# A change to a kernel

A Trainium2 kernel in Tile. Each change is traced through the code before it is run; then its result is given, and at the end why.

## The inputs

From the reference program:

~~~python
kernel_name = 'mk_gnn_preln_d1_gnn_r8_42dbf4'
_drawn_inputs = setup_inputs
def setup_inputs(seed: int=0):
    np.random.seed(seed)
    _w = jnp.asarray
    def _rec_inputs():
        import jax
        import jax.numpy as jnp
        _gk = jax.random.key(seed)
        x = -0.0003713 + 1 * jax.random.normal(jax.random.fold_in(_gk, 1), (12500, 128), jnp.float32)
        src = jax.random.randint(jax.random.fold_in(_gk, 2), (200000,), 0, 12500, jnp.int32)
        dst = jax.random.randint(jax.random.fold_in(_gk, 3), (200000,), 0, 12500, jnp.int32)
        _o = jnp.argsort(dst, stable=True)
        src = src[_o]
        dst = dst[_o]
        edge_weight = jax.random.uniform(jax.random.fold_in(_gk, 12), (200000,), jnp.float32, 0.0, 0.999999)
        return (x, src, dst, edge_weight)
    x, src, dst, edge_weight = _rec_inputs()
    def _L0_gnn_setup():
        import jax
        import jax.numpy as jnp
        import numpy as np
        N = 12500
        D = 128
        M = 200000
        TOPK = 16
        DECAY_LAMBDA = 1.0
        key = jax.random.key(seed)
        ks = jax.random.split(key, 7)
        scale = 1.0 / np.sqrt(D)
        return {'node_feats': jax.random.normal(ks[0], (N, D), jnp.float32), 'edge_index': jax.random.randint(ks[1], (2, M), 0, N, dtype=jnp.int64), 'edge_dt': jax.random.uniform(ks[2], (M,), jnp.float32), 'W_self': jax.random.normal(ks[3], (D, D), jnp.float32) * scale, 'W_msg': jax.random.normal(ks[4], (D, D), jnp.float32) * scale, 'W_Q': jax.random.normal(ks[5], (D, D), jnp.float32) * scale, 'W_K': jax.random.normal(ks[6], (D, D), jnp.float32) * scale}
    _L0_gnn_all = _L0_gnn_setup()
    _L0_gnn_in = {k: v for k, v in _L0_gnn_all.items() if k in ('W_self', 'W_msg', 'W_Q', 'W_K')}
    del _L0_gnn_all
    return {'x': x, 'src': src, 'dst': dst, 'edge_weight': edge_weight, 'L0_gnn_W_self': _L0_gnn_in['W_self'], 'L0_gnn_W_msg': _L0_gnn_in['W_msg'], 'L0_gnn_W_Q': _L0_gnn_in['W_Q'], 'L0_gnn_W_K': _L0_gnn_in['W_K']}
def setup_inputs(seed=0):
    import zlib
    import numpy as np
    out = dict(_drawn_inputs(seed))
    spreads = {}
    factors = {}
    for name, (base, spread) in spreads.items():
        noise = np.random.default_rng([zlib.crc32(name.encode()), seed]).standard_normal(out[name].shape)
        drawn = base * np.exp(spread * noise) if base else spread * noise
        out[name] = jnp.asarray(drawn.astype(out[name].dtype))
    for name, factor in factors.items():
        out[name] = (out[name] * factor).astype(out[name].dtype)
    return out
~~~

## The kernel

This version passes the check below. Parts that the changes do not touch are left out, as marked.

~~~python
import math
from contextlib import ExitStack
import concourse.bass as bass
import concourse.tile as tile
from concourse import mybir
from concourse.bass import ds
from concourse.masks import make_identity
from concourse._compat import with_exitstack
F32 = mybir.dt.float32
BF16 = mybir.dt.bfloat16
I32 = mybir.dt.int32
U32 = mybir.dt.uint32
U8 = mybir.dt.uint8
AF = mybir.ActivationFunctionType
OP = mybir.AluOpType
AX = mybir.AxisListType
SP = mybir.EngineType.SP
ACT = mybir.EngineType.Activation
PSUM = bass.MemoryType.PSUM
P = 128
TOPK = 16
EPS = 1e-5
NEG = -(2.0 ** 120)
FLOOR = -(2.0 ** 119)
GC = 12
NQ = 4
QC = GC // NQ
QN = P // NQ
SQ = 32
HALO = 64
QE = QC * P
HW = QE + HALO
WB = -(-HW // P)
CPR = 14
GPR = 2
MID = QN // 2 - 1
BIG = 2.0 ** 110
CUT = -(2.0 ** 75)
LOW = -(2.0 ** 126)
LEAST, MOST = 2.0 ** -30, 4.0
RAW = 6
XRUN = 5
HB = 9
QB = 4
LATE = 11
FIRST_OFF, FIRST_COLS = 15, 11
ACT_COLS = (0, 0, 0, 0, 0)
DVE_COLS = (0, 0, 0, 0, 0, 0, 0)
TABLE_AT = 105440
SG = 2
AHEAD = 6
BN = 512
BT = BN // P
REACH = 64
MQ = REACH + QN // 2
MA = 2 * REACH + QN
def largest_divisor(n, most):
    return max(d for d in range(1, most + 1) if n % d == 0)
def bc(ap, n):
    return ap.unsqueeze(2).to_broadcast([ap.shape[0], ap.shape[1], n])
def upper(ap):
    return ap.bitcast(BF16).rearrange("p (n two) -> p n two", two=2)[:, :, 1]
# ... lines 63 to 75 left out
):
    nc = tc.nc
    N, D = x.shape
    (M,) = src.shape
    assert D == P and N >= BN and M < 1 << 24
    NT = -(-N // P)
    LAST = N - (NT - 1) * P
    CH = -(-M // P)
    G = -(-CH // GC)
    U = NQ * G
    NL = N * QE // M
    assert NL * M == N * QE
    NB = -(-N // BN)
    assert (CH - GC * (G - 1)) % QC == 0
    UV = -(-M // QE)
    RW = CPR * P
    RR = -(-CH // CPR)
    RF = M // RW
    REM = M - RF * RW
    assert RR <= P and RF > 1 and (REM == 0 or REM >= P)
    CW = max(GC * (G + 1), RR * CPR)
    DW = GPR * GC * P
    DR = -(-G // GPR)
    DL = HALO + DW + P
    DF = M // DW
    DK = DF if M > DF * DW else DF - 1
    NW = GPR * NQ
    assert DR <= P and DK > 1 and DK * DW + P <= M and DK == DR - 1
    RG, FG = 4, 2
    assert DR * GPR % RG == 0
    const = ctx.enter_context(tc.tile_pool(name="const", bufs=1))
    dram = ctx.enter_context(tc.tile_pool(name="dram", bufs=1, space=bass.MemoryType.DRAM))
    psum = ctx.enter_context(tc.tile_pool(name="psum", bufs=1, space=PSUM))
    h_tab = dram.tile([N, D], F32, name="h_tab")
    m_rows = dram.tile([DR * GPR, NQ * 2 * HW], BF16, name="m_rows")
    h_edges = dram.tile([M, D], F32, name="h_edges")
    d_tab = dram.tile([RR * RW], F32, name="d_tab")
    a_tab = dram.tile([RR * RW], I32, name="a_tab")
    def bank(tag, bufs):
        return psum.tile([P, 512], F32, tag=tag, bufs=bufs, name=tag)
    ident = const.tile([P, P], F32, name="ident")
    ones = const.tile([P, 1], F32, name="ones")
    nvec = const.tile([P, 1], F32, name="nvec")
    nmod = const.tile([P, 1], F32, name="nmod")
    apart = const.tile([2 * NQ + 1, P], BF16, name="apart")
    rels = [const.tile([2 * NQ + 1, RG * HW], BF16, name=f"rels{i}") for i in range(2)]
    qh = [const.tile([P, NQ * QN], F32, name=f"qh{i}") for i in range(QB)]
    wt = [const.tile([P, WB * P], F32, name=f"wt{i}") for i in range(2)]
    wT = [const.tile([P, WB * P], F32, name=f"wT{i}") for i in range(2)]
    acc = [psum.tile([P, 2, P], F32, name=f"acc{k}") for k in range(2)]
    a_qk = const.tile([P, P], F32, name="a_qk")
    wselfT = const.tile([P, P], F32, name="wselfT")
    wmsgT = const.tile([P, P], F32, name="wmsgT")
    idx_all = const.tile([P, CW], I32, name="idx_all")
    row_i = const.tile([1, U], I32, name="row_i")
    any_i = const.tile([1, 1], I32, name="any_i")
    uns = const.tile([1, 1], F32, name="uns")
    rows_pool = ctx.enter_context(tc.tile_pool(name="rows", bufs=1))
    own = [min(GC, CH - GC * g) for g in range(G)]
    per_pass = sum(ACT_COLS) + sum(DVE_COLS)
    off = [0] * G
    for n, g in enumerate(range(FIRST_OFF, G - LATE)):
        off[g] = (n + 1) * per_pass // P - n * per_pass // P
        assert own[g] == GC and off[g] < QC
    in_turn = [(g, k) for g in range(G) for k in range(P * off[g])]
    begins = {g: FIRST_COLS + n // per_pass for n, (g, k) in enumerate(in_turn) if k == 0}
    for n, (g, k) in enumerate(in_turn):
        assert FIRST_COLS + n // per_pass <= g - 3
    T = [{} for _ in range(G)]
    def gather(g, j0, j1, index, table=h_tab):
        if j0 == 0:
            T[g]["hs"] = rows_pool.tile([P, GC, D], F32, name="hs", bufs=HB)
        for j in range(j0, j1):
            d = nc.gpsimd.indirect_dma_start(
                out=T[g]["hs"][:, j, :], out_offset=None, in_=table[0:N, :],
                in_offset=bass.IndirectOffsetOnAxis(ap=index(j), axis=0))
        return d
    AT_ONCE = 32
    SYNC = mybir.DependencyInfo(mybir.DependencyClass.Sync, mybir.DependencyReason.DATA)
    pe = {}
    def gathers_begun(gs, table, after=None):
        for g in gs:
            d = gather(g, 0, 1, lambda j: idx_all[:, GC * g + j:GC * g + j + 1], table)
            if after is not None:
                tc.add_manual_dep(d.ins, after.ins.name, SYNC, reason="behind a step of x's norms")
            gather(g, 1, own[g], lambda j: idx_all[:, GC * g + j:GC * g + j + 1], table)
    def mm(*args, **how):
        pe["last"] = nc.tensor.matmul(*args, **how)
    def turn(*args):
        pe["last"] = nc.tensor.transpose(*args)
    def gather_next(g):
        gather(g, 0, own[g] - off[g], lambda j: idx_all[:, GC * g + j:GC * g + j + 1])
    def row_stats(pool, rows, n, name, between=lambda: None):
        st = pool.tile([rows.shape[0], n, 6], F32, bufs=1, name=f"st{name}")
# ... lines 170 to 174 left out
        sm = pool.tile([rows.shape[0], n], F32, bufs=1, name=f"sm{name}")
        dm = pool.tile([rows.shape[0], n], F32, bufs=1, name=f"dm{name}")
        rs = pool.tile([rows.shape[0], n], F32, bufs=1, name=f"rs{name}")
# ... lines 178 to 186 left out
    def normed(rows, n0, n1, rs, sm):
        if n0 == 0:
            nc.vector.reciprocal(rs, rs)
            nc.vector.scalar_tensor_tensor(sm, sm, -0.5, rs, op0=OP.mult, op1=OP.mult)
        for t in range(n0, n1):
            norms.append(nc.scalar.activation(rows[:, t, :], rows[:, t, :], AF.Relu, bias=sm[:, t:t + 1],
                                              scale=rs[:, t:t + 1]))
    def raw_stats(g):
        T[g]["raw"] = row_stats(rows_pool, T[g]["hs"], own[g], f"r{g % 2}")
    def raw_normed(g):
        normed(T[g]["hs"], 0, own[g], *T[g]["raw"])
    B = [{} for _ in range(NB)]
    tiles_of = lambda b: -(-(min(N, BN * (b + 1)) - BN * b) // P)
    def block_loaded(into, table, b):
        n = min(N, BN * (b + 1)) - BN * b
        full = n // P
        if full:
            nc.sync.dma_start(into[:, 0:full, :],
                              table[BN * b:BN * b + P * full, :].rearrange("(t p) d -> p t d", p=P))
        if n > P * full:
            nc.sync.dma_start(into[0:n - P * full, full, :], table[BN * b + P * full:BN * b + n, :])
    def load_h(b, table=h_tab):
        B[b]["hb"] = hb = rows_pool.tile([P, BT, D], F32, name="hb", bufs=2)
        if BN * (b + 1) > N:
            nc.vector.memset(hb, 0.0)
        block_loaded(hb, table, b)
    later = []
    order = ctx.enter_context(ExitStack())
    order.enter_context(tc.manual_schedule())
    HP = largest_divisor(N, P)
    HT = N // HP
    sizes, left = [], HT
    for n in (5, 10, 20, 25, 25, 15):
        sizes.append(min(n, left))
        left -= sizes[-1]
    sizes = [n for n in sizes + [left] if n]
    cuts = [(a, b) for a, b in ((0, HP - HP % 16), (HP - HP % 16, HP)) if a < b]
    by_part = lambda a: a[0:N, :].rearrange("(p t) d -> p t d", t=HT)
    with tc.tile_pool(name="edges", bufs=1) as ep, ExitStack() as stage:
        prep = stage.enter_context(tc.tile_pool(name="prep", bufs=1))
        src_r = ep.tile([RR, RW], I32, name="src_r")
        dst_r = ep.tile([DR, DL], I32, name="dst_r")
        ew_r = ep.tile([RR, RW], F32, name="ew_r")
        m_r = ep.tile([DR, NW, 2, HW], BF16, name="m_r")
        b_i = ep.tile([1, U], I32, name="b_i")
        bad = ep.tile([P, 4], F32, name="bad")
        row = ep.tile([1, 2, U + 1], F32, name="row")
        line = ep.tile([1, UV], F32, name="line")
        ws = [ep.tile([P, P], F32, name=f"w{k}_sb") for k in range(4)]
        def sixteens(a, b):
            m = b - (b - a) % 16
            return [(p, q) for p, q in ((a, m), (m, b)) if p < q]
        def load_rows(t, a):
            for p0, p1 in sixteens(0, RF):
                nc.sync.dma_start(t[p0:p1, 0:RW], a[p0 * RW:p1 * RW].rearrange("(p c) -> p c", c=RW))
            if REM:
                nc.sync.dma_start(t[RF:RF + 1, 0:REM], a[RF * RW:M].rearrange("(p c) -> p c", p=1))
                nc.sync.dma_start(t[RF:RF + 1, REM:RW], a[0:RW - REM].rearrange("(p c) -> p c", p=1))
        def to_columns(rows, lo, put):
            for j0 in range(0, CPR, 4):
                j1 = min(j0 + 4, CPR)
                pt = bank("t", 2)
                for j in range(j0, j1):
                    nc.tensor.transpose(pt[:, (j - j0) * RR:(j - j0 + 1) * RR],
                                        rows[:, lo + j * P:lo + (j + 1) * P], ident[0:RR, 0:RR])
                put(lambda t: t[:, j0:j1, :],
                    pt[:, 0:(j1 - j0) * RR].rearrange("e (j p) -> e j p", p=RR))
        first_i = ep.tile([P, AHEAD], I32, name="first_i")
# ... lines 255 to 264 left out
        def load_dst():
            nc.sync.dma_start(dst_r[0:1, HALO:DL], dst[0:DW + P].rearrange("(p c) -> p c", p=1))
            for p0, p1 in sixteens(1, DK):
                nc.sync.dma_start(dst_r[p0:p1, :],
                                  bass.AP(dst.tensor, dst.offset + p0 * DW - HALO, [[DW, p1 - p0], [1, DL]]))
            nc.sync.dma_start(dst_r[DK:DK + 1, 0:HALO + M - DK * DW],
                              dst[DK * DW - HALO:M].rearrange("(p c) -> p c", p=1))
        xs, t = [], 0
        for i, n in enumerate(sizes):
            xg = prep.tile([HP, n, D], F32, name=f"xg{i}")
# ... lines 275 to 301 left out
        def finish(i):
            t0, n, xg = xs[i]
            normed(xg, 0, n, *stat[i])
            for a, b in cuts:
                nc.sync.dma_start(by_part(h_tab)[a:b, t0:t0 + n, :], xg[a:b])
            for node, g in pace.items():
                if t0 <= node < t0 + n:
                    gathers_begun((g,), x, norms[node])
        pace = {5: 1, 35: 2, 68: 3, 92: 4}
        first, count = row[:, 0, 0:U], row[:, 1, 0:U]
        side = ep.tile([P, NQ + 1], F32, name="side")
        lane = ep.tile([P, NQ], F32, name="lane")
        form = ep.tile([P, 2 * NQ + 1], F32, name="form")
        dst_f = dst_r.bitcast(F32)
        near = m_r[:, :, 0, :]
        def lanes_made():
# ... lines 318 to 327 left out
            mid = ep.tile([P, 1], F32, name="mid")
# ... lines 329 to 333 left out
        def firsts_made():
            nc.vector.tensor_scalar(row[:, 0, 1:UV], b_i[:, 1:UV], 1.0, None, op0=OP.add)
            nc.vector.tensor_sub(count, row[:, 0, 1:U + 1], first)
            nc.vector.tensor_copy(row_i, first)
            nc.vector.tensor_sub(line, row[:, 0, 0:UV], line)
        def nears_begun():
            gathers_begun((5,), x, nc.scalar.copy(dst_f, dst_r))
            for w in range(NW):
                c = HALO + QE * w
                nc.vector.tensor_scalar(near[:, w, :], dst_f[:, c:c + HW], dst_f[:, c - 1:c], float(MID + 1),
                                        op0=OP.subtract, op1=OP.subtract)
        def nears_made():
            nc.vector.tensor_scalar(near, near, -float(MID + 1), float(MID + 1), op0=OP.max, op1=OP.min)
        ahead = {1: lanes_made, 2: firsts_made}
        def between(i):
            if i in ahead:
                ahead[i]()
            finish(i)
        for i in range(len(xs)):
            if i + 1 < len(xs):
                stat[i + 1] = row_stats(prep, xs[i + 1][2], sizes[i + 1], f"x{i + 1}", lambda: between(i))
            else:
                raw_stats(0)
                finish(i)
        block0 = row_stats(rows_pool, B[0]["hb"], BT, "b0")
        raw_stats(1)
        nears_begun()
# ... lines 361 to 372 left out
        nc.scalar.copy(apart, pb[0:2 * NQ + 1, 0:P])
        normed(B[0]["hb"], 0, BT, *block0)
        raw_normed(1)
        fade = nc.scalar.activation(ew_r[:, 0:RW], ew_r[:, 0:RW], AF.Exp, scale=-1.0)
# ... lines 377 to 384 left out
        FP = 512
        fell = ep.tile([DR, DW // FP], F32, name="fell")
        drops = ep.tile([DR, DW], BF16, name="drops")
# ... lines 388 to 393 left out
        spill = ep.tile([DR, NW], F32, name="spill")
        ends_at = lambda c: dst_f[:, c:c + DW - QE + 1:QE]
        c = HALO + QE
        nc.vector.tensor_tensor(spill, ends_at(c - 1), ends_at(c + HALO), op=OP.is_equal)
        nc.vector.tensor_reduce(bad[0:DR, 2:3], spill, axis=AX.X, op=OP.add)
        nc.vector.tensor_reduce(bad[0:DR, 1:2], fell, axis=AX.X, op=OP.add)
        ends = ep.tile([RR, 2], F32, name="ends")
        nc.vector.tensor_reduce(ends[:, 0:1], ew_r[:, 0:RW], axis=AX.X, op=OP.min)
        nc.vector.tensor_reduce(ends[:, 1:2], ew_r[:, 0:RW], axis=AX.X, op=OP.max)
        nc.vector.tensor_scalar(ends[:, 0:1], ends[:, 0:1], LEAST, None, op0=OP.is_lt)
        nc.vector.tensor_scalar(ends[:, 1:2], ends[:, 1:2], MOST, None, op0=OP.is_gt)
        nc.vector.tensor_add(bad[0:RR, 0:1], ends[:, 0:1], ends[:, 1:2])
        flags = ep.tile([1, 4], F32, name="flags")
# ... lines 407 to 412 left out
        badc = rows_pool.tile([P, 4], F32, name="badc")
        nc.vector.tensor_copy(badc, bad)
    def all_checked():
        pb = bank("t", 2)
        nc.tensor.matmul(pb[0:1, 0:4], lhsT=ones, rhs=badc, start=True, stop=True)
        total = rows_pool.tile([1, 1], F32, name="total")
        nc.vector.tensor_reduce(total, pb[0:1, 0:4], axis=AX.X, op=OP.add)
        nc.vector.tensor_scalar(any_i, total, 1.0, None, op0=OP.min)
        nc.vector.tensor_scalar(uns, pb[0:1, 1:2], 1.0, None, op0=OP.min)
    later += [all_checked]
    def to_out(pool, po, hT_cols, agg, rden, x_t):
        agn = pool.tile([P, D], F32, name="agn")
        nc.scalar.activation(agn, agg, AF.Copy, scale=rden)
        nc.tensor.transpose(po[:, 0:P], agn, ident)
        aggT = pool.tile([P, P], F32, name="aggT")
        nc.scalar.copy(aggT, po[:, 0:P])
        nc.tensor.matmul(po[:, P:2 * P], lhsT=hT_cols, rhs=wselfT, start=True, stop=False)
        nc.tensor.matmul(po[:, P:2 * P], lhsT=aggT, rhs=wmsgT, start=False, stop=True)
        o = pool.tile([P, D], F32, name="o")
        nc.vector.scalar_tensor_tensor(o, po[:, P:2 * P], 0.0, x_t, op0=OP.max, op1=OP.add)
        return o
    def softmax_rest(pool, v16):
        top = pool.tile([P, 1], F32, name="top")
        nc.vector.tensor_scalar(top, v16[:, 0:1], FLOOR, None, op0=OP.max)
        nm = pool.tile([P, 1], F32, name="nm")
        nc.vector.tensor_scalar(nm, top, -1.0, None, op0=OP.mult)
        e16 = pool.tile([P, TOPK], F32, name="e16")
        den = pool.tile([P, 1], F32, name="den")
        nc.scalar.activation(e16, v16, AF.Exp, bias=nm, accum_out=den)
        rden = pool.tile([P, 1], F32, name="rden")
        nc.vector.tensor_scalar(rden, den, 0.25, None, op0=OP.max)
        nc.vector.reciprocal(rden, rden)
        return top, e16, rden
    with tc.tile_pool(name="win", bufs=2) as win:
        starts = {}
        table = win.tile([P, NB * BN], F32, name="table", bufs=1)
        def behind(d, product):
            if product is not None:
                tc.add_manual_dep(d.ins, product.ins.name, SYNC, reason="behind the last of some products")
        def starts_known(g):
            n = min(SG, G - g)
            valid = min(NQ * n, UV - NQ * g)
            _, found = nc.values_load_multi_w_load_instructions(
                row_i[0:1, NQ * g:NQ * g + valid], engines=[ACT], min_val=0, max_val=N,
                skip_runtime_bounds_check_because="nodes' numbers")
            for k, st in enumerate(found):
                starts[NQ * g + k] = st
        def at_window(u, base, cols):
            st = nc.s_assert_within(starts[u] - base, 0, cols - QN, skip_runtime_bounds_check_because="told by line")
            return ds(st, QN)
        windows = lambda g: own[g] // QC
        def h_turned(b):
            B[b]["ph"] = po = bank("o", 2)
            for t in range(tiles_of(b)):
                turn(po[:, t * P:(t + 1) * P], B[b]["hb"][:, t, :], ident)
        def h_out(b, by=None):
            n = tiles_of(b) * P
            B[b]["hT"] = table[:, BN * b:BN * b + BN]
            (by or nc.scalar.copy)(B[b]["hT"][:, 0:n], B[b]["ph"][:, 0:n])
        def q_made(b):
            n = tiles_of(b) * P
            B[b]["pq"] = po = bank("o", 2)
            mm(po[:, 0:n], lhsT=a_qk, rhs=B[b]["hT"][:, 0:n], start=True, stop=True)
        def q_window(b):
            if "q" not in B[b]:
                B[b]["q"] = win.tile([P, MQ + BN + MQ], F32, name="qw", bufs=4)
            return B[b]["q"]
        def q_out(b):
            n = tiles_of(b) * P
            po = B[b]["pq"]
            nc.scalar.copy(q_window(b)[:, MQ:MQ + n], po[:, 0:n])
            if b:
                nc.scalar.copy(q_window(b - 1)[:, MQ + BN:], po[:, 0:MQ])
            if b + 1 < NB:
                nc.scalar.copy(q_window(b + 1)[:, 0:MQ], po[:, BN - MQ:BN])
        def placed(g):
            if g % SG == 0:
                starts_known(g)
            for h in range(windows(g)):
                u = NQ * g + h
                b = (NL * u + QN // 2) // BN
                d = nc.scalar.copy(qh[g % QB][:, QN * h:QN * (h + 1)],
                                   B[b]["q"][:, at_window(u, BN * b - MQ, MQ + BN + MQ)])
                if h == 0 and g >= QB:
                    behind(d, T[g - QB]["scored"])
            T[g]["placed"] = d
        def load_faded(g0):
            into = win.tile([P, FG, HW], F32, name="faded")
            n = min(FG, G - g0)
            for g in range(g0, g0 + n):
                T[g]["faded"] = into[:, g - g0, :]
            whole = [k for k in range(n) if windows(g0 + k) == NQ]
            for k in [k for k in range(n) if k not in whole]:
                g = g0 + k
                nc.sync.dma_start(into[0:QN * windows(g), k, :],
                                  bass.AP(d_tab.tensor, d_tab.offset + GC * P * g, [[QE, windows(g)], [0, QN], [1, HW]]))
                nc.sync.dma_start(into[QN * windows(g):, k, :],
                                  bass.AP(d_tab.tensor, d_tab.offset + GC * P * g, [[0, P - QN * windows(g)], [1, HW]]))
            for h in range(NQ if whole else 0):
                nc.sync.dma_start(into[QN * h:QN * (h + 1), 0:len(whole), :],
                                  bass.AP(d_tab.tensor, d_tab.offset + GC * P * g0 + QE * h,
                                          [[0, QN], [GC * P, len(whole)], [1, HW]]))
        def load_rels(g):
            if g % RG == 0:
                d = nc.sync.dma_start(rels[g // RG % 2][0:2 * NQ, :].rearrange("k (g c) -> k g c", g=RG),
                                  m_rows[g:g + RG, :].rearrange("g (k c) -> k g c", k=2 * NQ))
                if g >= 2 * RG:
                    behind(d, T[g - RG - 1]["scored"])
            if g % FG == 0:
                load_faded(g)
        def numbers_loaded(g):
            T[g]["numbers"] = t = win.tile([1, P * off[g]], I32, name="numbers", bufs=3)
            T[g]["cols"] = win.tile([P, P * off[g]], F32, name="cols", bufs=5)
            e = (GC * (g + 1) - off[g]) * P
            nc.sync.dma_start(t, a_tab[e:e + P * off[g]].rearrange("(o p) -> o p", o=1))
        def at_byte(st):
            return nc.s_assert_within(st - TABLE_AT, 0, 4 * (N - 1),
                                      skip_runtime_bounds_check_because="four times a node's number")
        class Stream:
            def __init__(self, engine, copy, first, ns):
                self.engine, self.copy, self.first, self.ns = engine, copy, first, ns
                self.known = []
            def begin(self, i):
                n = (i - FIRST_COLS) * per_pass + self.first
                self.left = in_turn[n:n + sum(self.ns)] if n >= 0 else []
            def know(self, slot):
                mine, self.left = self.left[:self.ns[slot]], self.left[self.ns[slot]:]
                for g in sorted({g for g, k in mine}):
                    ks = [k for h, k in mine if h == g]
                    _, found = nc.values_load_multi_w_load_instructions(
                        T[g]["numbers"][0:1, ks[0]:ks[-1] + 1], engines=[self.engine], min_val=TABLE_AT,
                        max_val=TABLE_AT + 4 * (N - 1), skip_runtime_bounds_check_because="made of nodes' numbers")
                    self.known += [(g, k, st) for k, st in zip(ks, found)]
            def take(self, n=None):
                mine = self.known[:n]
                self.known = self.known[len(mine):]
                for g, k, st in mine:
                    self.copy(T[g]["cols"].bitcast(U8)[:, 4 * k:4 * k + 4], table.bitcast(U8)[:, ds(at_byte(st), 4)])
            def both(self, slot):
                self.know(slot)
                self.take()
        on_act = Stream(ACT, nc.scalar.copy, 0, ACT_COLS)
        on_dve = Stream(mybir.EngineType.DVE, nc.vector.tensor_copy, sum(ACT_COLS), DVE_COLS)
        def turned_begun(g):
            if "hdT" not in T[g]:
                T[g]["hdT"] = win.tile([P, GC * P], F32, name="hdT", bufs=3)
                if g == G - 1:
                    assert own[g] < GC
                    nc.vector.memset(T[g]["hdT"][:, own[g] * P:own[g] * P + HALO], 0.0)
        def edges_by_turns(g, c, m=4, by=None):
            gathered = own[g] - off[g]
            n = min(m, gathered - c)
            columned = off[g] and c + m >= own[g]
            if n > 0:
                turned_begun(g)
                pt = bank("t", 2)
                for j in range(n):
                    turn(pt[:, j * P:(j + 1) * P], T[g]["hs"][:, c + j, :], ident)
                if columned:
                    for j in range(off[g]):
                        turn(pt[:, (n + j) * P:(n + j + 1) * P], T[g]["cols"][:, j * P:(j + 1) * P], ident)
                out = by or (nc.vector.tensor_copy if c == 0 else nc.scalar.copy)
                T[g]["turned"] = out(T[g]["hdT"][:, c * P:(c + n) * P], pt[:, 0:n * P])
                if c == 0:
                    T[g]["first"] = T[g]["turned"]
                if columned:
                    T[g]["rows"] = win.tile([P, P * off[g]], F32, name="rows", bufs=4)
                    nc.vector.tensor_copy(T[g]["rows"], pt[:, n * P:(n + off[g]) * P])
                if g == 1 and c + n == GC:
                    gathers_begun((RAW + 2,), h_tab, T[g]["turned"])
        def pieces(g, h):
            a, b = QE * h, QE * (h + 1)
            cut = P * (own[g] - off[g])
            if b < P * own[g] or g == G - 1:
                out = [(0, T[g]["hdT"][:, a:b + HALO])]
            elif off[g]:
                out = [(0, T[g]["hdT"][:, a:cut])] if a < cut else []
                out += [(cut - a, T[g]["cols"]), (QE, T[g + 1]["hdT"][:, 0:HALO])]
            else:
                out = [(0, T[g]["hdT"][:, a:b]), (QE, T[g + 1]["hdT"][:, 0:HALO])]
            return out
        def scores(g, *hs):
# ... lines 595 to 597 left out
            for h in hs:
                if h == 0:
                    mm(ps[:, 0:HW], lhsT=apart, rhs=rels[g // RG % 2][:, HW * (g % RG):HW * (g % RG + 1)],
                       start=True, stop=True)
                    for what in ("placed", "turned"):
                        behind(pe["last"], T[g].get(what))
                    if NQ - 1 in hs and g + 1 < G:
                        behind(pe["last"], T[g + 1].get("first"))
                if h < windows(g):
                    for c, these in pieces(g, h):
                        mm(ps[QN * h:QN * (h + 1), c:c + these.shape[1]], lhsT=qh[g % QB][:, QN * h:QN * (h + 1)],
                           rhs=these, start=False, stop=True, skip_group_check=True)
                    T[g]["scored"] = pe["last"]
        def searched(g):
            best_begun(g)
            first_out(g)
            exps(g)
            second(g)
            second_out(g)
            weights(g)
            one_over_sum(g)
        def best_begun(g, stream=None):
            T[g]["s"] = s = win.tile([P, HW], F32, name="s", bufs=1)
            T[g]["v16"] = v16 = win.tile([P, TOPK], F32, name="v16")
            T[g]["nm"] = nm = win.tile([P, 1], F32, name="nm")
            nc.vector.tensor_tensor(s, T[g]["ps"][:, 0:HW], T[g]["faded"], op=OP.mult)
            if stream:
                stream.both(0)
            nc.vector.max(v16[:, 0:8], s)
            if stream:
                stream.both(1)
            nc.vector.tensor_scalar(nm, v16[:, 0:1], CUT, -1.0, op0=OP.max, op1=OP.mult)
        def first_out(g):
            T[g]["rest"] = rest = win.tile([P, HW], F32, name="rest", bufs=1)
            nc.vector.match_replace(rest, T[g]["v16"][:, 0:8], T[g]["s"], LOW)
        def second(g):
            nc.vector.max(T[g]["v16"][:, 8:16], T[g]["rest"])
        def second_out(g):
            nc.vector.match_replace(T[g]["rest"], T[g]["v16"][:, 8:16], T[g]["rest"], LOW)
        def exps(g):
            ps = T[g]["ps"][:, 0:HW]
            nc.scalar.activation(ps, T[g]["s"], AF.Exp, bias=T[g]["nm"])
        def weights(g):
            T[g]["den"] = den = win.tile([P, 1], F32, name="den")
            nc.vector.scalar_tensor_tensor(wt[g % 2][:, 0:HW], T[g]["rest"], LOW, T[g]["ps"][:, 0:HW],
                                           op0=OP.is_equal, op1=OP.mult, accum_out=den)
        def one_over_sum(g):
            T[g]["rden"] = rden = win.tile([P, 1], F32, name="rden", bufs=8)
            nc.vector.tensor_scalar(rden, T[g]["den"], 0.25, None, op0=OP.max)
            nc.vector.reciprocal(rden, rden)
        def weights_turned(g):
            T[g]["pw"] = pw = bank("t", 2)
            for k in range(WB):
                turn(pw[:, k * P:(k + 1) * P], wt[g % 2][:, k * P:(k + 1) * P], ident)
        def weights_out(g):
            of = lambda t, order: t.rearrange(f"p ({order} n) -> p k q n", n=QN, k=WB)
            nc.scalar.copy(of(wT[g % 2], "q k"), of(T[g]["pw"], "k q"))
        def sums(g):
# ... lines 656 to 660 left out
            parts += [(h, k) for k in range(QC + 1) for h in range(n)
                      if k < full[h] and not (h in shared and k == QC) and not (h - 1 in shared and k == 0)]
            for i, (h, k) in enumerate(parts):
                j = QC * h + k
                rows = T[g]["hs"][:, j, :] if j < own[g] else T[g + 1]["hs"][:, 0, :]
                if own[g] - off[g] <= j < own[g]:
                    at = D * (j - (own[g] - off[g]))
                    rows = T[g]["rows"][:, at:at + D]
                wide = 2 if i < len(shared) else 1
                c = WB * QN * h + QN * k
                mm(pa[QN * h:QN * (h + wide), :], lhsT=wT[g % 2][:, c:c + QN * wide], rhs=rows,
                   start=wide == 2 or not begun[h], stop=True, skip_group_check=True)
                begun[h] = True
            T[g]["summed"] = pe["last"]
            if HB <= g + HB < G:
                gather_next(g + HB)
        def means(g):
            means_begun(g)
            means_turned(g)
        def means_begun(g):
            n = QN * windows(g)
            T[g]["mean"] = mean = win.tile([P, D], F32, name="mean")
            d = nc.scalar.activation(mean[0:n, :], acc[g % 2][0:n, 0, :], AF.Copy, scale=T[g]["rden"][0:n, :])
            behind(d, T[g]["summed"])
        def means_turned(g):
            n = QN * windows(g)
            turn(acc[g % 2][:, 1, 0:n], T[g]["mean"][0:n, :], ident[0:n, 0:n])
            T[g]["mean_turned"] = pe["last"]
        def sums_out(g, between=lambda: None):
            for h in range(windows(g)):
                between()
                u = NQ * g + h
                for b in range(NB):
                    if BN * b - REACH - QN < NL * u < BN * (b + 1) + REACH:
                        if "sum" not in B[b]:
                            B[b]["sum"] = win.tile([P, MA + BN + MA], F32, name="sum", bufs=3)
                            if b == NB - 1:
                                nc.vector.memset(B[b]["sum"], 0.0)
                        d = nc.scalar.copy(B[b]["sum"][:, at_window(u, BN * b - MA, MA + BN + MA)],
                                       acc[g % 2][:, 1, QN * h:QN * (h + 1)])
        def load_x(b):
            B[b]["x"] = xb = win.tile([P, BT, D], F32, name="xb")
            if BN * (b + 1) > N:
                nc.vector.memset(xb, 0.0)
            block_loaded(xb, x, b)
        def products(b):
            B[b]["po"] = po = bank("o", 2)
            for t in range(tiles_of(b)):
                c = slice(t * P, (t + 1) * P)
                mm(po[:, c], lhsT=B[b]["hT"][:, c], rhs=wselfT, start=True, stop=False)
                mm(po[:, c], lhsT=B[b]["sum"][:, MA + t * P:MA + (t + 1) * P], rhs=wmsgT, start=False, stop=True)
        def output(b):
            n = tiles_of(b)
            B[b]["o"] = o = win.tile([P, BT, D], F32, name="o")
            nc.vector.scalar_tensor_tensor(o[:, 0:n, :], B[b]["po"][:, 0:n * P].rearrange("p (t d) -> p t d", d=D), 0.0,
                                           B[b]["x"][:, 0:n, :], op0=OP.max, op1=OP.add)
        def store(b):
            o = B[b]["stored"] = B[b]["o"]
            n = min(N, BN * (b + 1)) - BN * b
            full = n // P
            if full:
                nc.sync.dma_start(out[BN * b:BN * b + P * full, :].rearrange("(t p) d -> p t d", p=P), o[:, 0:full, :])
            if n > P * full:
                nc.sync.dma_start(out[BN * b + P * full:BN * b + n, :], o[0:n - P * full, full, :])
        def at(g, stage, *args):
            if 0 <= g < G:
                stage(g, *args)
        need_q = [-(-(BN * b - REACH - QN + 1 - NL * (NQ - 1)) // (NL * NQ)) for b in range(NB)]
        full_at = [min(G, -(-(BN * (b + 1) + REACH) // (NL * NQ))) - 1 for b in range(NB)]
        def blocks(stage, when, i):
            for b in range(NB):
                if when[b] == i:
                    stage(b)
        load_rels(0)
        h_turned(0)
        h_out(0)
        q_made(0)
        q_out(0)
        in_pass = lambda i: range(2 * i + 3, min(2 * i + 5, NB)) if i >= -1 else range(0)
        for b in in_pass(-1):
            load_h(b)
        END = G - LATE - 1
        done = {"means": [], "out": []}
        def some_means(i, g):
            while len(done["out"]) < g - 1:
                some_out(i, len(done["out"]))
            means(g)
            done["means"].append(i)
        def some_out(i, g, between=lambda: None):
            sums_out(g, between)
            done["out"].append(i)
        for i in range(-2, END + 1):
            more = i < END
            if i + 2 >= FG:
                at(i + 2, load_rels)
            for g, n in begins.items():
                if n == i + 1:
                    numbers_loaded(g)
            on_act.begin(i)
            on_dve.begin(i)
            for b in range(NB):
                if "o" in B[b] and "stored" not in B[b]:
                    store(b)
            if i >= 0:
                best_begun(i, on_dve)
                first_out(i)
                on_dve.both(2)
                exps(i)
            on_act.both(0)
            if i >= 1:
                sums(i - 1)
                means_begun(i - 1)
            on_act.both(1)
            blocks(q_out, [None] + need_q[1:], i + 3)
            if more:
                edges_by_turns(i + 2, 0, by=nc.scalar.copy)
            on_act.both(2)
            if i >= 1:
                means_turned(i - 1)
                done["means"].append(i)
            if more:
                at(i + 1, placed)
                edges_by_turns(i + 2, 4, by=nc.scalar.copy)
            on_act.both(3)
            if more and i + 1 >= 0:
                scores(i + 1, *range(NQ))
            if i >= 0:
                second(i)
                on_dve.both(3)
                second_out(i)
                on_dve.both(4)
                weights(i)
                on_dve.both(5)
                one_over_sum(i)
                weights_turned(i)
                weights_out(i)
            on_act.know(4)
            if i >= 1:
                some_out(i, i - 1, lambda: on_act.take(ACT_COLS[4] // NQ))
            on_act.take()
            if more:
                edges_by_turns(i + 2, 8, by=nc.vector.tensor_copy)
            on_dve.both(6)
            for b in in_pass(i):
                h_turned(b)
                h_out(b, nc.vector.tensor_copy)
            for b in in_pass(i + 1):
                if "hb" not in B[b]:
                    load_h(b)
            blocks(q_made, [None] + need_q[1:], i + 5)
            for b in range(NB):
                if "po" in B[b] and "o" not in B[b] and B[b]["made"] < i:
                    output(b)
                if "po" not in B[b] and full_at[b] < len(done["out"]):
                    load_x(b)
                    products(b)
                    B[b]["made"] = i
            if 0 <= i + 3 - 2 and i + 3 < RAW and i + 3 >= 2:
                raw_stats(i + 3)
                raw_normed(i + 3)
            if i > 0 and later:
                later.pop(0)()
        sums(END)
        def written(g):
            for b in range(NB):
                if full_at[b] <= g:
                    for key, stage in (("x", load_x), ("po", products), ("o", output), ("stored", store)):
                        if key not in B[b]:
                            stage(b)
        while len(done["means"]) <= END:
            some_means(END, len(done["means"]))
        while len(done["out"]) <= END:
            some_out(END, len(done["out"]))
        def begun(g):
            edges_by_turns(g, 0, 1)
        begun(END + 2)
        for g in range(END + 2, G):
            p, i, r = g - 1, g - 2, g - 2
            at(g, load_rels)
            for b in range(NB):
                if full_at[b] <= p and "x" not in B[b]:
                    load_x(b)
            early = g < G - 2
            if r > END:
                weights_turned(r)
            if r > END:
                weights_out(r)
            blocks(q_out, [None] + need_q[1:], i + 3)
            if p == END + 1:
                placed(p)
            if g == G - 1:
                placed(g)
                edges_by_turns(g, 1, 3, by=nc.scalar.copy)
            scores(p, *range(NQ))
            if g == G - 1:
                scores(g, *range(NQ))
            if r - 1 > END:
                means(r - 1)
            if r > END:
                sums(r)
            if r - 1 > END:
                sums_out(r - 1)
            if early:
                placed(g)
            searched(p)
            if g < G - 1:
                edges_by_turns(g, 1, 3, by=nc.scalar.copy)
            if r - 1 > END:
                written(r - 1)
            blocks(q_made, [None] + need_q[1:], i + 5)
            edges_by_turns(g, 4, by=nc.scalar.copy)
            if g < G - 1:
                if not early:
                    placed(g)
                begun(g + 1)
                edges_by_turns(g, 8, by=nc.vector.tensor_copy)
        p, g = G - 2, G - 1
        means(r)
        sums_out(r)
        searched(g)
        weights_turned(p)
        weights_out(p)
        sums(p)
        written(p - 1)
        weights_turned(g)
        weights_out(g)
        means(p)
        sums(g)
        sums_out(p)
        means(g)
        sums_out(g)
        written(g)
    assert not later
    order.close()
    GR = 4
    GP = largest_divisor(M // GR, P)
    GE = GR * GP
    NCHUNK = M // GE
    NB = NT + 1
    assert NCHUNK * GE == M and NB <= P
    with tc.tile_pool(name="gen", bufs=1) as gen, tc.If(nc.values_load(
            any_i[0:1, 0:1], min_val=0, max_val=1,
            skip_runtime_bounds_check_because="0 or 1") > 0):
        iot = gen.tile([P, TOPK + GE], F32, name="iot")
        nc.gpsimd.iota(iot, pattern=[[1, TOPK + GE]], base=0, channel_multiplier=0,
                       allow_small_or_imprecise_dtypes=True)
        cand = gen.tile([P, TOPK + GE], F32, name="cand")
        csrc = gen.tile([P, TOPK + GE], F32, name="csrc")
        v16 = gen.tile([P, TOPK], F32, name="v16g")
        gT = gen.tile([P, P], F32, name="gTg")
        hTt = gen.tile([P, P], F32, name="hTt")
        nid_t = gen.tile([P, 1], F32, name="nid_t")
        rows_i = gen.tile([1, 3, NT], I32, name="rows_i")
        nid_g = gen.tile([P, NT], F32, name="nid_g")
# ... lines 915 to 919 left out
        CP = largest_divisor(M, P)
        all_i = gen.tile([CP, M // CP], I32, name="gall_i")
        nc.sync.dma_start(all_i, dst.rearrange("(p c) -> p c", p=CP))
        all_f = gen.tile([CP, M // CP], F32, name="gall_f")
        nc.vector.tensor_copy(all_f, all_i)
        less = all_i.bitcast(F32)
        count = gen.tile([CP, NB], F32, name="gcount")
        for b in range(NB):
            nc.vector.tensor_scalar(less, all_f, float(P * b), None, op0=OP.is_lt)
            nc.vector.tensor_reduce(count[:, b:b + 1], less, axis=AX.X, op=OP.add)
        pb = bank("s", 2)
        nc.tensor.matmul(pb[0:1, 0:NB], lhsT=ones[0:CP, :], rhs=count, start=True, stop=True)
        row = gen.tile([1, 4, NT + 1], F32, name="grow")
        lo, hi, clo, chi = row[:, 0, 0:NT], row[:, 0, 1:NB], row[:, 1, 0:NT], row[:, 2, 0:NT]
        spread = row[:, 3, 0:1]
        nc.vector.tensor_copy(row[:, 0, 0:NB], pb[0:1, 0:NB])
        nc.vector.tensor_scalar(spread, uns, float(NCHUNK), 1.0, op0=OP.mult, op1=OP.add)
        nc.vector.tensor_scalar(clo, lo, 1.0 / GE, spread, op0=OP.mult, op1=OP.subtract)
# ... lines 938 to 940 left out
        nc.vector.tensor_scalar(chi, hi, 1.0 / GE, spread, op0=OP.mult, op1=OP.add)
        nc.vector.tensor_scalar(chi, chi, float(NCHUNK), None, op0=OP.min)
        nc.vector.tensor_copy(rows_i[:, 1, :], clo)
        nc.vector.tensor_copy(rows_i[:, 2, :], chi)
        def named_rows(put, numbers, n):
            for e in range(0, n, AT_ONCE):
                f = min(e + AT_ONCE, n)
                _, found = nc.values_load_multi_w_load_instructions(
                    numbers[0:1, e:f], engines=[SP], min_val=0, max_val=N - 1,
                    skip_runtime_bounds_check_because="nodes' numbers")
                for k, st in enumerate(found):
                    nc.sync.dma_start(put(e + k), h_tab[ds(st, 1), :])
        with tc.For_i(0, M // GP, 1) as c:
            e_1 = gen.tile([1, GP], I32, name="ge_1")
            nc.sync.dma_start(e_1, src[ds(c * GP, GP)].rearrange("(o p) -> o p", o=1))
            r_1 = gen.tile([GP, D], F32, name="gr_1")
            named_rows(lambda e: r_1[e:e + 1, :], e_1, GP)
            nc.sync.dma_start(h_edges[ds(c * GP, GP), :], r_1)
        def chunk(k):
            k = nc.s_assert_within(k, 0, NCHUNK - 1,
                                   skip_runtime_bounds_check_because="the loop ends at NCHUNK or before")
            e_w = gen.tile([GR, GP], F32, name="ge_w")
            nc.sync.dma_start(e_w, ew[ds(k * GE, GE)].rearrange("(c p) -> c p", p=GP))
            dstb = gen.tile([P, GE], I32, name="gdstb")
            nc.sync.dma_start(dstb, dst[ds(k * GE, GE)].partition_broadcast(P))
            srcb = gen.tile([P, GE], I32, name="gsrcb")
# ... lines 967 to 969 left out
            dec = gen.tile([GP, GR], F32, name="gdec")
            nc.scalar.activation(dec, pe[0:GP, 64:64 + GR], AF.Exp, scale=-1.0)
            hs = gen.tile([GP, GR, D], F32, name="ghs")
# ... lines 973 to 977 left out
            hdT = gen.tile([P, GE], F32, name="ghdT")
# ... lines 979 to 981 left out
            mask = gen.tile([P, GE], BF16, name="gmask")
# ... lines 983 to 985 left out
            at = gen.tile([P, TOPK], U32, name="gat")
            rest = gen.tile([P, TOPK + GE], F32, name="grest")
# ... lines 988 to 992 left out
            at_f = gen.tile([P, TOPK], F32, name="gat_f")
            nc.vector.tensor_copy(at_f, at)
            new = gen.tile([P, TOPK], F32, name="gnew")
# ... lines 996 to 999 left out
            nc.vector.tensor_copy(csrc[:, 0:TOPK], new)
        def known(field, T, most, engines=None):
            more = {} if engines is None else {"engines": engines}
            return nc.values_load(rows_i[0:1, field, ds(T, 1)], min_val=0, max_val=most,
                                  skip_runtime_bounds_check_because="clamped above", **more)
        with tc.For_i(0, NT, 1) as T:
            n0 = known(0, T, N - P)
            nc.vector.tensor_copy(nid_t, nid_g[:, ds(T, 1)])
            h_r = gen.tile([P, D], F32, name="gh_r")
            nc.sync.dma_start(h_r, h_tab[ds(n0, P), :])
            x_t = gen.tile([P, D], F32, name="gx_t")
# ... lines 1011 to 1018 left out
            nc.vector.memset(csrc[:, 0:TOPK], 0.0)
            with tc.For_i(known(1, T, NCHUNK), known(2, T, NCHUNK), 1) as k:
                chunk(k)
            _, e16, rden = softmax_rest(gen, cand[:, 0:TOPK])
            agg = gen.tile([P, D], F32, name="gagg")
            nc.vector.memset(agg, 0.0)
            with tc.For_i(0, TOPK, 1) as j:
                pick = gen.tile([P, 2], F32, name="gpick")
# ... lines 1027 to 1030 left out
                idx = gen.tile([1, P], I32, name="gidx16")
                nc.vector.tensor_copy(idx, pj[0:1, 0:P])
                hj = gen.tile([P, D], F32, name="ghj")
# ... lines 1034 to 1037 left out
_INS = ["x", "src", "dst", "edge_weight", "L0_gnn_W_self", "L0_gnn_W_msg", "L0_gnn_W_Q", "L0_gnn_W_K"]
def kernel(**inputs):
# ... lines 1040 to 1046 left out
    for name in _INS:
        a = _np.ascontiguousarray(inputs[name])
        arrays[f"in_{name}_dram"] = a
        args.append(nc.dram_tensor(f"in_{name}_dram", a.shape, _mybir.dt.from_np(a.dtype), kind="ExternalInput").ap())
    shape = arrays["in_x_dram"].shape
    args.append(nc.dram_tensor("out_0_dram", shape, F32, kind="ExternalOutput").ap())
# ... lines 1053 to 1057 left out
~~~

## The check

Each version is built for the chip and then run in the instruction-level simulator with its race detector on. The run must end, and the outputs must be finite and agree with the reference within bounds. A version can fail by a data race, a semaphore race, a deadlock, NaN or inf, wrong values, a read of memory that it has not written, or a refusal by the build. The simulator fills memory that was never written with NaN and refuses most reads of bytes that still belong to an earlier tile. Tile gives a tile its slot at its first write; tiles of one tag take their slots in the order in which the code first writes them, while other ready work may be reordered; a deadlock over slots is found when the kernel is built. The race detector takes semaphore waits and drains, with what follows from them, as order. Queue order serves between TensorE's matmuls and transposes, except in the row-tile case below; on another engine it does not order a compute instruction's write after an earlier compute instruction's read, whatever the distance. It also counts as data races, when nothing orders them, two engines on one PSUM bank and 32-partition quadrant, reads included; two matmuls from different row tiles of one tiling mode into one bank and quadrant; and two Pool instructions in which different Q7 cores both read or both write the same 16 partitions, the cores being counted from each operand's start partition. A wait on an engine's compute instruction covers its earlier compute instructions. Most reads of SBUF or PSUM bytes last written under another tensor's name are refused, padding included.

## Change 1, to the kernel above

~~~diff
--- before.py
+++ after.py
@@ -43,9 +43,10 @@
 HB = 9
 QB = 4
 LATE = 11
-FIRST_OFF, FIRST_COLS = 15, 11
-ACT_COLS = (0, 0, 0, 0, 0)
-DVE_COLS = (0, 0, 0, 0, 0, 0, 0)
+FIRST_OFF, FIRST_COLS = 10, 6
+PER = 3
+ACT_COLS = (12, 8, 12, 12, 26)
+DVE_COLS = (12, 13, 13, 13, 13, 13, 13)
 TABLE_AT = 105440
 SG = 2
 AHEAD = 6
@@ -134,7 +135,7 @@
     own = [min(GC, CH - GC * g) for g in range(G)]
     per_pass = sum(ACT_COLS) + sum(DVE_COLS)
     off = [0] * G
-    for n, g in enumerate(range(FIRST_OFF, G - LATE)):
+    for n, g in enumerate(range(FIRST_OFF, G - 1)):
         off[g] = (n + 1) * per_pass // P - n * per_pass // P
         assert own[g] == GC and off[g] < QC
     in_turn = [(g, k) for g in range(G) for k in range(P * off[g])]
@@ -469,6 +470,8 @@
             n = tiles_of(b) * P
             B[b]["hT"] = table[:, BN * b:BN * b + BN]
             (by or nc.scalar.copy)(B[b]["hT"][:, 0:n], B[b]["ph"][:, 0:n])
+            if n < BN:
+                nc.vector.memset(B[b]["hT"][:, n:], 0.0)
         def q_made(b):
             n = tiles_of(b) * P
             B[b]["pq"] = po = bank("o", 2)
@@ -608,13 +611,18 @@
                         mm(ps[QN * h:QN * (h + 1), c:c + these.shape[1]], lhsT=qh[g % QB][:, QN * h:QN * (h + 1)],
                            rhs=these, start=False, stop=True, skip_group_check=True)
                     T[g]["scored"] = pe["last"]
-        def searched(g):
-            best_begun(g)
+        def searched(g, stream=None):
+            behind_it = (lambda slot: stream.both(slot)) if stream else (lambda slot: None)
+            best_begun(g, stream)
             first_out(g)
+            behind_it(2)
             exps(g)
             second(g)
+            behind_it(3)
             second_out(g)
+            behind_it(4)
             weights(g)
+            behind_it(5)
             one_over_sum(g)
         def best_begun(g, stream=None):
             T[g]["s"] = s = win.tile([P, HW], F32, name="s", bufs=1)
@@ -736,8 +744,8 @@
         h_out(0)
         q_made(0)
         q_out(0)
-        in_pass = lambda i: range(2 * i + 3, min(2 * i + 5, NB)) if i >= -1 else range(0)
-        for b in in_pass(-1):
+        in_pass = lambda i: range(PER * i + PER + 1, min(PER * (i + 2) + 1, NB)) if i >= -1 else range(0)
+        for b in (1, 2):
             load_h(b)
         END = G - LATE - 1
         done = {"means": [], "out": []}
@@ -804,9 +812,8 @@
             for b in in_pass(i):
                 h_turned(b)
                 h_out(b, nc.vector.tensor_copy)
-            for b in in_pass(i + 1):
-                if "hb" not in B[b]:
-                    load_h(b)
+                if b + 2 < NB:
+                    load_h(b + 2)
             blocks(q_made, [None] + need_q[1:], i + 5)
             for b in range(NB):
                 if "po" in B[b] and "o" not in B[b] and B[b]["made"] < i:
@@ -841,13 +848,20 @@
                 if full_at[b] <= p and "x" not in B[b]:
                     load_x(b)
             early = g < G - 2
+            for c, n in begins.items():
+                if n == p and p > END + 1:
+                    numbers_loaded(c)
+            on_act.begin(p - 1 if p > END + 1 else -2)
+            on_dve.begin(p - 1 if p > END + 1 else -2)
             if r > END:
                 weights_turned(r)
             if r > END:
                 weights_out(r)
+            on_act.both(0)
             blocks(q_out, [None] + need_q[1:], i + 3)
             if p == END + 1:
                 placed(p)
+            on_act.both(1)
             if g == G - 1:
                 placed(g)
                 edges_by_turns(g, 1, 3, by=nc.scalar.copy)
@@ -862,13 +876,17 @@
                 sums_out(r - 1)
             if early:
                 placed(g)
-            searched(p)
+            on_act.both(2)
+            searched(p, on_dve)
             if g < G - 1:
                 edges_by_turns(g, 1, 3, by=nc.scalar.copy)
+            on_act.both(3)
             if r - 1 > END:
                 written(r - 1)
             blocks(q_made, [None] + need_q[1:], i + 5)
             edges_by_turns(g, 4, by=nc.scalar.copy)
+            on_act.both(4)
+            on_dve.both(6)
             if g < G - 1:
                 if not early:
                     placed(g)
@@ -890,7 +908,7 @@
         means(g)
         sums_out(g)
         written(g)
-    assert not later
+    assert not later and not on_act.known and not on_dve.known
     order.close()
     GR = 4
     GP = largest_divisor(M // GR, P)
~~~

### Trace

1. The diff, hunk by hunk.
- Constants: `FIRST_OFF, FIRST_COLS` go from 15, 11 to 10, 6; `PER = 3` is new; `ACT_COLS` sums to 70 and `DVE_COLS` to 90, formerly zero. They drive `off`, `in_turn`, `begins` and the tags "numbers", "cols" and "rows".
- `off` is filled up to G - 2 instead of G - LATE - 1.
- `h_out` gains a DVE memset of the unused end of a block in `table`.
- `searched` gains a stream argument, with column copies between its DVE steps.
- `in_pass` is generalised by `PER`; blocks 1 and 2 are preloaded; tag "hb", bufs=2.
- The main loop loads `b + 2` behind block `b`.
- The tail gets `numbers_loaded`, `begin`, and `both` slots 0 to 4 on ACT and 0 to 6 on DVE.
- The final assert also requires that no known columns remain.

2. Sizes. CH = ceil(200000/128) = 1563 and G = 131, with 3 chunks in the last group. QE = 384, HW = 448, NL = 24, NB = ceil(12500/512) = 25, END = 131 - 11 - 1 = 119, per_pass = 160.

3. Do the schedule asserts hold? For group 10+m, `off` is floor(160(m+1)/128) - floor(160m/128): 1, 1, 1, 2 repeating, below QC = 3. Groups 10 to 129 have 12 chunks. The last column of group 10+m has index at most 160(m+1)-1, so its pass is at most 6+m = g-4, and the assert asks for g-3. The total is 150*128 = 19200 = 120 passes, 6 to 125. Both asserts hold.

4. Do the tail passes continue the main ones? Pass 119 runs in the main loop. The tail uses `on_act.begin(p - 1 if p > END + 1 else -2)`: p = 120 gives -2, where n is negative and `left` is empty; p = 121 gives pass 120; p = 126 gives 125. `numbers_loaded(c)` runs for n == p, one pass ahead, and n == 120 was loaded at i = 119. Each ACT and DVE slot 0 to 4 and 0 to 6 occurs once per iteration, so the lists drain and the new assert closes this.

5. Slots of "numbers", bufs=3. Starts 0, 128, 256, 384, 640, 768 give passes 6, 6, 7, 8, 10, 10. Loads come one pass earlier: groups 10 and 11 at pass 5, 12 at pass 6, 13 at pass 7. Group 13 needs group 10's slot, whose columns 0 to 127 are read in pass 6. Groups 14 and 15 load at pass 9 over groups 11 (last read in pass 7) and 12 (last read in pass 8). No cycle.

6. Slots of "cols", bufs=5. A tile lives from its first copy to `scores(g)`, in pass g-1. At pass 10 groups 11 to 15 are live, exactly five, and group 10 was scored in pass 9. At pass 14 groups 15 to 19 are live, and 14 was scored in pass 13. It fits with no spare slot. "rows", bufs=4: written at pass g-2 and read by `sums(g)` at pass g+1 or earlier, before that pass's new write, so three survive.

7. Shapes in `edges_by_turns(g, 8)`: n = 12 - off - 8 is 3 or 2, plus off, four chunks of 128 in one bank. In `pieces(g, 3)`, a = 1152 and cut = 1408 or 1280; the three pieces make 448 columns. For h = 2 the end is 1216, below cut. These close.

8. SBUF space, roughly in bytes. Const: rels 7168, qh 2048, wt and wT 8192, three weights 1536, idx_all 6336, row_i 2096, others about 800, near 28200. Rows: hs 55296, hb 4096, statistics near 1000. Win: table 51200, qw 10752, faded 7168, numbers 3072, cols 5120, hdT 18432, rows 4096, s and rest 3584, sum 9984, x and o 8192, mean 1024, small near 300. That is about 211,500 against about 212,800 usable. Part of `row_stats` is left out and padding is not exact, so the total cannot be formed finally; no overflow is shown.

9. The prefetch: `load_h(1)` and `load_h(2)` use two "hb" slots. Block 0's readers, `h_turned(0)` among them, come earlier in the code. In pass -1, `load_h(3)` follows `h_turned(1)`, and so on; `b + 2 < NB` bounds the end. Every block is loaded before it is turned.

10. Is `table` whole before the first column is read? The readers are `self.copy(T[g]["cols"]...[:, 4 * k:4 * k + 4], table.bitcast(U8)[:, ds(at_byte(st), 4)])`, whose offset is four times a node's number. The writers are `h_out(b, ...)` into `table[:, BN * b:BN * b + BN]`. Now `in_pass(i)` is `range(3*i + 4, min(3*i + 7, 25))`:
- i = -1: blocks 1, 2, 3.
- i = 0: 4, 5, 6.
- i = 3: 13, 14, 15.
- i = 5: 19, 20, 21.
- i = 6: 22, 23, 24.

So the last three blocks are written in pass 6, near its end, behind `on_dve.both(6)`.

11. When are the first columns read? At i = 6, `begin` gives n = 0 for ACT and n = 70 for DVE, so `left` holds 70 and 90 columns. `best_begun(6, on_dve)` already runs `stream.both(0)`, and `on_act.both(0)` follows shortly after. All 160 copies of pass 6 stand in the code ahead of `h_out(22)`. In the version before, `range(2*i+3, 2*i+5)` ended with 23 and 24 at i = 10 and the columns began at 11, one pass later. With `PER = 3` the columns would need to begin at 7.

12. Can the copies be spared those blocks? Their numbers come from `a_tab` for group 10's last chunk and the first 32 edges of group 11's. `src` is `randint(0, 12500)`, so nodes of 11264 and above are about a tenth: some 16 of 160 copies. None missing has a probability near 0.9^160. Tile orders a later write behind an earlier read; it cannot bring forward data that the code writes afterwards, and `tc.manual_schedule()` is in force.

13. What lies in those bytes? `table` sits in "win", opened after "edges" and its "prep" closed, whose xg tiles alone took 100*512 = 51200 bytes per partition. Blocks 22 to 24 start 45056 bytes into `table`. The bytes are either an earlier tile's, whose read is refused, or never written and NaN. The added memset covers only block 24's end, also in pass 6, so it does not help.

14. Weighing. The streams, slots and tail numbering close; the space is tight but shows no overflow. The read of `table` in pass 6 before `h_out(22)` to `h_out(24)` is practically certain on every schedule. The forecast is a refused read of bytes the table has not yet written.

Verdict before the run: it reads memory that it has not written, or goes out of bounds (chance of passing: 4 in 100).

### Result

The version read memory that it had not written, or went out of bounds.

~~~text
RuntimeError: Attempt to read data for sbuf tensor table_996 (id: 102) accessed memory that's potentially conflicting with
  - line_110 (line 235, id: 35)
~~~

## Trying a fix

Steps 10 and 11 found this fault. The message's `table_996` is `table`; `line_110` is the earlier tile `line`, whose bytes were still its own. The columns of pass 6 precede `h_out(22)` to `h_out(24)`; beginning at 7 puts every read behind them and keeps the assert on `g - 3`.

~~~diff
--- before.py
+++ after.py
@@ -44,5 +44,5 @@
 QB = 4
 LATE = 11
-FIRST_OFF, FIRST_COLS = 10, 6
+FIRST_OFF, FIRST_COLS = 10, 7
 PER = 3
 ACT_COLS = (12, 8, 12, 12, 26)
~~~

Columns now run in passes 7 to 126, after all 25 blocks are in `table`. Group 10+m ends by pass 7+m, exactly g-3, one pass before its turn. At most four "cols" tiles are live before the scores, and the tail, whose last pass is 128, still drains pass 126. The spare pass is used up and no space is added. A second fault in column values or in left-out lines may show; passing is more likely. Chance of passing: 77 in 100.

The patched version passed the check.

The run confirms that starting at pass 7 puts every column copy behind the last block; the patched version was not run on a chip. That cures the fault, since Tile can order a read only behind a write that stands earlier. All 120 passes of columns remain, but they begin one pass later and the margin in the assert on `g - 3` is gone. Another place: `PER = 4` writes blocks 21 to 24 in pass 4.

## Why change 1 failed

The check refuses most reads of bytes that still belong to an earlier tile, and Tile orders a read only behind writes that the code makes before it. Before the change no column was ever copied: `ACT_COLS` and `DVE_COLS` were all zero, so `table` had no reader at a run-time offset. On a chip the result would be wrong as well: stale bytes go into `cols`, hence into scores and summed rows (not run).

The trace in hindsight. The forecast was right, and by the real cause; steps 10 and 11 decided it. Step 11's last remark, that with `PER = 3` the columns would need to begin at 7, is what the patched version does, and it passed. Step 11 has one false remark about the earlier kernel, "the columns began at 11": there `per_pass` is 0, `off` is all zero and no column is ever copied. Its end of `in_pass` at i = 10 recounts correctly. Step 12 leans on the making of `a_tab`, which is not printed, for the spread of the node numbers. Step 13's earlier-tile alternative is the one that occurred. Step 8's open space total, near 211,500 of about 212,800 bytes, is settled too, since the version was built and ran.

To carry over. When a change adds or moves a reader with run-time offsets, or changes how fast its table is filled, compute the pass that writes the last block and the first pass that reads. If they are the same pass, compare their places in the code within it.
